# A change to a kernel

A Trainium2 kernel in raw Bass. Each change is traced through the code before it is run; then its result is given, and at the end why.

## The inputs

From the reference program:

~~~python
kernel_name = 'mk_audio_tower_d1_tok_audfeat512_r4_8d91f5'
~~~

The reference program's inputs, by name, type and shape:

~~~text
x: float32 [64, 196, 96]
L0_tok_kv_w: float32 [1152, 96]
L0_tok_kv_g: float32 [1152]
L0_tok_kv_b: float32 [1152]
L0_tok_kv_m: float32 [1152]
L0_tok_kv_v: float32 [1152]
L0_tok_q_w: float32 [384, 96]
L0_tok_q_g: float32 [384]
L0_tok_q_b: float32 [384]
L0_tok_q_m: float32 [384]
L0_tok_q_v: float32 [384]
L0_tok_proj_w: float32 [128, 768]
L0_tok_proj_g: float32 [128]
L0_tok_proj_b: float32 [128]
L0_tok_proj_m: float32 [128]
L0_tok_proj_v: float32 [128]
L0_tok_attention_biases: float32 [12, 196]
L0_tok_bias_idxs: int32 [49, 196]
L0_attn_W_Q: float32 [128, 128]
L0_attn_W_K: float32 [128, 128]
L0_attn_W_V: float32 [128, 128]
L0_attn_W_G: float32 [128, 128]
L0_attn_W_O: float32 [128, 128]
L0_attn_gn_weight: float32 [128]
L0_attn_gn_bias: float32 [128]
L0_ffn_gate_w: float32 [128, 16]
L0_ffn_w1: float32 [16, 128, 512]
L0_ffn_b1: float32 [16, 512]
L0_ffn_w2: float32 [16, 512, 128]
L0_ffn_b2: float32 [16, 128]
L0_ffn_sw1: float32 [128, 512]
L0_ffn_sb1: float32 [512]
L0_ffn_sw2: float32 [512, 128]
L0_ffn_sb2: float32 [128]
~~~

## The kernel

This version passes the check below. Parts that the changes do not touch are left out, as marked.

~~~python
import math
from contextlib import ExitStack
import numpy as np
import concourse.bass as bass
from concourse import mybir
F32 = mybir.dt.float32
BF16 = mybir.dt.bfloat16
I32 = mybir.dt.int32
ALU = mybir.AluOpType
ACT = mybir.ActivationFunctionType
AX = mybir.AxisListType
ds = bass.ds
B, RES, STRIDE = 64, 14, 2
N = RES * RES
# ... lines 15 to 25 left out
T2 = 2 * NQ
# ... lines 27 to 30 left out
TG = 4
NG = NP // TG
GT = TG * T2
E = 16
HID = 512
HC = HID // 128
CAP = T // E
TH = CAP // 2
EC = 8
ROW = D + E
SA, SB_ = -(-CAP // 16), 16
SLOTS = SA * SB_
RING = 4
EG = 8
def chunk_rows(c):
    return min(CR, ROWS - c * CR)
def build(nc, d, out):
    with ExitStack() as ctx:
        tok_scope = ExitStack()
        scope = [ctx]
        def sb(name, shape, dt=F32):
            return scope[0].enter_context(nc.sbuf_tensor(name, shape, dt))
        def sem(name):
            return ctx.enter_context(nc.semaphore(name))
        bank = [ctx.enter_context(nc.psum_tensor(f"bank{k}", [128, 512], F32)) for k in range(8)]
        s_bank, t_bank, m_bank = bank[0:3], bank[3:5], bank[5:8]
        prob_rows = nc.dram_tensor("prob_rows", [T, ROW], F32).ap()
        list_d = nc.dram_tensor("list_scratch", [E, SLOTS], F32).ap()
        bias_d = nc.dram_tensor("bias_scratch", [3, H, NQ * N], F32).ap()
        ident = sb("ident", [128, 128])
        w_q, w_k, w_o = (sb(n, [D, D]) for n in ("w_q", "w_k", "w_o"))
        w_vg = sb("w_vg", [D, 2 * D])
        head_mask = sb("head_mask", [D, RH])
        decay = sb("decay", [T2, RH, T2])
        gn_w, gn_b = sb("gn_w", [T2, D]), sb("gn_b", [T2, D])
        gate_w = sb("gate_w", [D, E])
        sw1, sw2 = sb("sw1", [D, HID]), sb("sw2", [128, HC, D])
        sb1, sb2 = sb("sb1", [128, HC]), sb("sb2", [T2, D])
        same_expert = sb("same_expert", [128, 128])
        before = sb("before", [128, 128])
        iota_slot = sb("iota_slot", [T2, SB_])
# ... lines 72 to 77 stand in the diff
        bias_cols = sb("bias_cols", [HALF, 2, H])
        q_w = sb("q_w", [KD, H, C])
        k_w = sb("k_w", [KD, H, C])
        par_qk = sb("par_qk", [KD, 4, 2 * H])
        s_qk = sb("s_qk", [KD, 2, 2 * H])
        q_aug = sb("q_aug", [KD, H, CA])
        k_aug = sb("k_aug", [KD, H, CA])
        qk_mat = sb("qk_mat", [CA, H, CA])
        par_v = sb("par_v", [128, 4, DH + D])
        s_v = sb("s_v", [128, 2, DH + D])
        v_w = sb("v_w", [C, DH])
        v_aug = sb("v_aug", [CA, H, VD + 1])
        proj = sb("proj", [128, DH // 128, D])
        idx_f = sb("idx_f", [HALF, 2, 7 * N], I32)
        onehot = [sb(f"onehot{p}", [HALF, 2, 7 * N], BF16) for p in range(2)]
        bias_rest = sb("bias_rest", [HALF, 2, H])
        bias_parts = sb("bias_parts", [HALF, 2, 3, 32], BF16)
        bias_out = sb("bias_out", [96, 2, 7 * N])
        bias_neg = sb("bias_neg", [CR, CH, N])
        bias_low = sb("bias_low", [CR, 2, CH, N])
        x_t = [sb(f"x_t{p}", [CA, 2 * N]) for p in range(2)]
        x_n = [sb(f"x_n{p}", [HALF, 4, CA]) for p in range(2)]
        g_t = sb("g_t", [CA, 2, ROWS])
        probs = sb("probs", [CR, 2, CH, N])
        neg_max = sb("neg_max", [CR, 2, CH])
        p_t = sb("p_t", [HALF, 2, ROWS])
        px_t = sb("px_t", [CA, H, T2])
        o_rec = sb("o_rec", [T2, 2, H // 2])
        o_sb = sb("o_sb", [T2, DH])
        o_u = sb("o_u", [T2, DH])
        o_a = sb("o_a", [T2, DH])
        three = sb("three", [T2, 1])
# ... lines 110 to 121 left out
        stats2 = sb("stats2", [T2, TG, 6])
        mean_var2 = sb("mean_var2", [T2, TG, 2])
        mean_all, rstd_all = sb("mean_all", [T2, NP]), sb("rstd_all", [T2, NP])
        hn = [sb(f"hn{p}", [T2, TG, D]) for p in range(2)]
        ret_scope = ExitStack()
        scope[0] = ret_scope
        ln_t = sb("ln_t", [D, GT])
        k_t = sb("k_t", [D, GT])
        v_sb = sb("v_sb", [T2, TG, D])
        gate_all = sb("gate_all", [T2, NP, D])
        q_heads = [sb(f"q_heads{p}", [D, RH, T2]) for p in range(2)]
        sc_tmp = sb("sc_tmp", [T2, RH // 2, T2])
        sc = [sb(f"sc{p}", [T2, RH, T2]) for p in range(2)]
        ret = sb("ret", [T2, TG * RH, RD])
        ret_c = sb("ret_c", [T2, TG * RH, RD])
        ret_sq = sb("ret_sq", [T2, TG * RH, RD])
        ret_n = sb("ret_n", [T2, TG, D])
        gmean = sb("gmean", [T2, TG * RH])
        gstd = sb("gstd", [T2, TG * RH])
        z = [sb(f"z{p}", [T2, TG, D]) for p in range(2)]
        z_t = [sb(f"z_t{p}", [D, GT]) for p in range(2)]
        ret_scope.close()
        scope[0] = ctx
        prob_j = sb("prob_j", [T2, TG, E * EC])
        xp = sb("xp", [128, GT])
        thr = sb("thr", [128, 1], I32)
        digit = sb("digit", [128, 2, 3], I32)
        cand, mask, flip = (sb(n, [128, 3], I32) for n in ("cand", "mask", "flip"))
        cnt = sb("cnt", [128, 3])
        above, equal, scan_e, sel, scan_s = (sb(n, [128, GT]) for n in ("above", "equal", "scan_e", "sel", "scan_s"))
        col = sb("col", [128, 4])
        hid = [sb(f"hid{p}", [128, HC, GT]) for p in range(2)]
# ... lines 154 to 159 stand in the diff
        hot_b = sb("hot_b", [T2, TG, EC, E, SB_], BF16)
        list_t = sb("list_t", [EG * SA, 2, EG, SB_])
        list_s = sb("list_s", [EG * SA, 2, SB_])
        list_r = sb("list_r", [2 * E, TH])
        idx_all = sb("idx_all", [TH, 2 * E], I32)
        idx2 = [sb(f"idx2{p}", [TH, 2], I32) for p in range(RING)]
        tok = [[sb(f"tok{p}{s}", [TH, ROW]) for s in range(2)] for p in range(RING)]
        tok_t = [sb(f"tok_t{p}", [D, CAP]) for p in range(2)]
        w1 = [sb(f"w1{p}", [D, HID]) for p in range(RING)]
        w2 = [sb(f"w2{p}", [128, HC, D]) for p in range(RING)]
        b1 = [sb(f"b1{p}", [128, HC]) for p in range(RING)]
        b2 = [sb(f"b2{p}", [TH, D]) for p in range(RING)]
        ehid = [sb(f"ehid{p}", [128, HC, CAP]) for p in range(2)]
        y = [[sb(f"y{p}{s}", [TH, D]) for s in range(2)] for p in range(RING)]
        small_in, wts2_in = sem("small_in"), sem("wts2_in")
        names = ("step ln_step gn_step stat_step var_ready std_ready ln_ready lt_ready lt_copied q_ready k_ready k_copied vg_ready vg_copied qm_made "
# ... lines 176 to 189 stand in the diff
        tok_in = [sem(f"tok_in{p}") for p in range(RING)]
        ew_in = [sem(f"ew_in{p}") for p in range(RING)]
        out_rows = out.rearrange("(i p) c -> p i c", p=T2)
        const_in = sem("const_in")
        wts_in = sem("wts_in")
        idx_in = [sem(f"idx_in{p}") for p in range(2)]
        bias_back = sem("bias_back")
        bias_stored = [sem(f"bias_stored{p}") for p in range(2)]
        ones_set = sem("ones_set")
        x_in = [sem(f"x_in{p}") for p in range(2)]
        set_dve = sem("set_dve")
        set_act = sem("set_act")
        bank_read, parts_done = sem("bank_read"), sem("parts_done")
        mat_ready = sem("mat_ready")
        mat_copied = sem("mat_copied")
        hot_made = sem("hot_made")
        bias_mm = sem("bias_mm")
        bias_copied = sem("bias_copied")
        g_ready, g_copied = sem("g_ready"), sem("g_copied")
        s_ready, s_taken = sem("s_ready"), sem("s_taken")
        ttr_done, exp_done = sem("ttr_done"), sem("exp_done")
        t_ready, pt_copied = sem("t_ready"), sem("pt_copied")
        px_ready, px_copied = sem("px_ready"), sem("px_copied")
        o_ready, o_read, o_rec_done = sem("o_ready"), sem("o_read"), sem("o_rec_done")
        u_ready, a_ready = sem("u_ready"), sem("a_ready")
        at_ready, at_copied = sem("at_ready"), sem("at_copied")
        h_ready, h_copied = sem("h_ready"), sem("h_copied")
        dve_waited, pool_waited = sem("dve_waited"), sem("pool_waited")
        idx_flat = d["idx"].rearrange("q k -> (q k)")
        W7 = 7 * N
        def row_of_h(g):
            return h_all[:, g, :]
        with nc.Block() as block:
            @block.sync
            def _(sp):
# ... lines 225 to 251 left out
                for part, o in ((0, bias_neg[:]), (1, bias_low[:, 0]), (2, bias_low[:, 1])):
                    flat = bias_d[part].rearrange("h (q k) -> (h q) k", k=N)
                    sp.dma_start(o[:, 0:CH - 1, :], flat[0:(CH - 1) * CR].rearrange("(c p) k -> p c k", p=CR)).then_inc(bias_back, 16)
                    sp.dma_start(o[0:chunk_rows(CH - 1), CH - 1, :], flat[(CH - 1) * CR:ROWS]).then_inc(bias_back, 16)
                for o, n in ((w_q, "w_q"), (w_k, "w_k"), (w_vg, "w_vg"), (w_o, "w_o"), (head_mask, "head_mask"), (decay, "decay"),
                             (gate_w, "gate_w"), (sw1, "sw1"), (sw2, "sw2"), (sb1, "sb1"), (same_expert, "same_expert"),
                             (before, "before"), (iota_slot, "iota_slot"), (tok_col, "tok_col"), (tile_num, "tile_num"), (diag, "diag")):
# ... lines 259 to 280 left out
                sp.wait_ge(list_done, 1)
                sp.dma_start(list_d.rearrange("(g e) (a b) -> (e a) g b", g=2, a=SA), list_s[:]).then_inc(list_out, 16)
# ... lines 283 to 291 left out
            def _(pool):
# ... lines 293 to 297 left out
                    nc.gpsimd.memset(x_n[p][:, :, C:CA], 1.0).then_inc(ones_set, 1)
                pool.wait_ge(h_copied, NP)
                pool.wait_ge(wts2_in, WTS2)
                def decay_b(g, u, first=False):
                    k = TG * g + u
                    pool.wait_ge(sb_copied, k + 1)
                    if not (first and u < 2):
                        pool.wait_ge(pv_ready, k - 1)
                    nc.gpsimd.tensor_tensor(sc[u % 2][:, RH // 2:RH, :], sc_tmp[:], decay[:, RH // 2:RH, :], ALU.mult).then_inc(sb_done, 1)
                def squares(g):
                    pool.wait_ge(c_ready, g + 1)
                    nc.gpsimd.tensor_tensor(ret_sq[:], ret_c[:], ret_c[:], ALU.mult).then_inc(sq_ready, 1)
                def gate_input(g):
                    pool.wait_ge(gn_ready, g + 1)
                    nc.gpsimd.tensor_tensor(ret_n[:], ret_n[:], gn_w[:].unsqueeze(1).to_broadcast([T2, TG, D]), ALU.mult).then_inc(pool_step, 1)
                    pool.wait_ge(pool_step, 2 * g + 1)
                    nc.gpsimd.tensor_tensor(ret_n[:], ret_n[:], gn_b[:].unsqueeze(1).to_broadcast([T2, TG, D]), ALU.add).then_inc(pool_step, 1)
                    pool.wait_ge(pool_step, 2 * g + 2)
                    zg = gate_all[:, ds(TG * g, TG), :]
                    nc.gpsimd.tensor_tensor(zg, ret_n[:], zg, ALU.add).then_inc(z_done, 1)
                for u in range(TG):
                    decay_b(0, u, first=True)
                with pool.Fori(1, NG) as g:
                    decay_b(g, 0)
                    decay_b(g, 1)
                    squares(g - 1)
                    decay_b(g, 2)
                    decay_b(g, 3)
                    gate_input(g - 1)
                squares(NG - 1)
                gate_input(NG - 1)
                with pool.Fori(0, NG // 2) as j:
# ... lines 330 to 335 stand in the diff
                pool.wait_ge(sb2_added, 1)
                with pool.Fori(0, NG // 2) as j:
                    for p in range(2):
                        add_residual(2 * j + p, p)
                def gather(e, p):
                    nc.gpsimd.tensor_copy(idx2[p][:, 0:1], idx_all[:, ds(e, 1)])
                    nc.gpsimd.tensor_copy(idx2[p][:, 1:2], idx_all[:, ds(e + E, 1)]).then_inc(idx_copied, 1)
                    pool.wait_ge(idx_copied, e + 1)
                    pool.sem_inc(pool_waited, 1)
                    for s in range(2):
                        nc.gpsimd.indirect_dma_start(out=tok[p][s][:], out_offset=None, in_=prob_rows,
                                                     in_offset=bass.IndirectOffsetOnAxis(ap=idx2[p][:, s:s + 1], axis=0)).then_inc(tok_in[p], 16)
                pool.wait_ge(table_out, 16)
                pool.wait_ge(lr_done, 1)
                for e in range(RING - 1):
                    gather(e, e)
                for p in range(2):
                    pool.wait_ge(out_sent[p], 16 * NG // 2)
                def before_scattered(e):
                    if not (isinstance(e, int) and e == 0):
                        pool.wait_ge(scattered, 32 * e)
                def scatter(e, p):
                    pool.wait_ge(y_done, 2 * e + 2)
                    pool.sem_inc(pool_waited, 1)
                    for s in range(2):
                        nc.gpsimd.indirect_dma_start(out=out, out_offset=bass.IndirectOffsetOnAxis(ap=idx2[p][:, s:s + 1], axis=0),
                                                     in_=y[p][s][:], in_offset=None, compute_op=ALU.add).then_inc(scattered, 16)
                def step_expert(e, p):
                    before_scattered(e)
                    gather(e + RING - 1, (p - 1) % RING)
                    scatter(e, p)
                for e in range(RING):
# ... lines 368 to 376 left out
            def _(act):
                for k in range(7):
                    if k >= 2:
                        act.wait_ge(bias_stored[k % 2], 48 * (k // 2))
                    for n in range(4):
                        act.wait_ge(bias_mm, 4 * k + n + 1)
                        last = nc.scalar.mul(bias_out[:, k % 2, n * 343:(n + 1) * 343], s_bank[n % 2][0:96, 0:343], -1.0)
# ... lines 384 to 503 left out
                    if not first:
                        act.wait_ge(lg_ready, g - 1)
                    nc.scalar.copy(hn_g[p][:], bank[2 * p][:, 0:GT]).then_inc(hng_copied, 1)
                    nc.scalar.copy(hn_t[:, ds(GT * g, GT)], bank[2 * p][:, 0:GT]).then_inc(hnt_copied, 1)
                def take_logits(g, p):
                    act.wait_ge(lg_ready, g + 1)
                    nc.scalar.copy(logit[:, ds(TG * g, TG), :], bank[1 + 2 * p][0:T2, 0:TG * E].rearrange("p (u e) -> p u e", u=TG)).then_inc(lg_done, 1)
                copy_hnt(0, 0, True)
                copy_hnt(1, 1, True)
                take_logits(0, 0)
                with act.Fori(1, NG // 2) as j:
                    for p in range(2):
                        copy_hnt(2 * j + p, p)
                        take_logits(2 * j + p - 1, 1 - p)
                take_logits(NG - 1, 1)
                act.wait_ge(lx_ready, 1)
                nc.scalar.activation(logit[:], logit[:], ACT.Exp).then_inc(le_ready, 1)
                def gelu_shared(g, p, first=False):
                    for c in range(HC):
                        act.wait_ge(sh_ready, HC * g + c + 1)
                        if c == 0 and not first:
                            act.wait_ge(shy_ready, g - 1)
                        nc.scalar.activation(hid[p][:, c, :], bank[c][:, 0:GT], ACT.Gelu_apprx_tanh, bias=sb1[:, c:c + 1]).then_inc(sh_gelu, 1)
                def take_shared(g, p, first=False):
                    act.wait_ge(shy_ready, g + 1)
                    if not first:
                        act.wait_ge(out_sent[p], 16 * ((g - p) // 2) if isinstance(g, int) else 8 * (g - p))
                    nc.scalar.copy(out_g[p][:], bank[5 + 2 * p][0:T2, :].rearrange("p (u c) -> p u c", u=TG)).then_inc(shy_taken, 1)
                for g in range(2):
                    gelu_shared(g, g, True)
                    take_shared(g, g, True)
                with act.Fori(1, NG // 2) as j:
# ... lines 536 to 541 stand in the diff
                def gelu_expert(e, p):
                    for c in range(HC):
                        act.wait_ge(eh_ready, 2 * e + c // 2 + 1)
                        nc.scalar.activation(ehid[p % 2][:, c, :], bank[1 + c // 2][:, (c % 2) * CAP:(c % 2 + 1) * CAP], ACT.Gelu_apprx_tanh,
                                             bias=b1[p][:, c:c + 1]).then_inc(eh_gelu, 1)
                copy_tt(0, 0)
                with act.Fori(0, E // RING - 1) as j:
                    for p in range(RING):
                        gelu_expert(RING * j + p, p)
                        copy_tt(RING * j + p + 1, 1 - p % 2)
                for p in range(RING - 1):
                    gelu_expert(E - RING + p, p)
                    copy_tt(E - RING + p + 1, 1 - p % 2)
                gelu_expert(E - 1, RING - 1)
            @block.vector
            def _(dve):
                done = [0]
                def setup(ins):
                    done[0] += 1
                    ins.then_inc(set_dve, 1)
                    return done[0]
                def hot(k):
                    dve.wait_ge(idx_in[k % 2], 16 * (k // 2 + 1))
                    if k >= 2:
                        dve.wait_ge(bias_mm, 4 * (k - 1))
                    nc.vector.tensor_scalar(onehot[k % 2][:, 0, :], idx_f[:, k % 2, :], iota_off[:, 0:1], None, ALU.is_equal)
                    nc.vector.tensor_scalar(onehot[k % 2][:, 1, :], idx_f[:, k % 2, :], iota_off[:, 1:2], None, ALU.is_equal).then_inc(hot_made, 1)
                dve.wait_ge(const_in, 32)
                nc.vector.memset(bias_parts[:], 0.0).then_inc(parts_done, 1)
                dve.wait_ge(parts_done, 1)
                nc.vector.tensor_copy(bias_parts[:, :, 0, 0:H], bias_cols[:]).then_inc(parts_done, 1)
                dve.wait_ge(parts_done, 2)
# ... lines 574 to 580 left out
                for k in range(3):
                    hot(k)
# ... lines 583 to 585 left out
                for n, (s, par) in enumerate(((s_qk, par_qk), (s_v, par_v))):
                    dve.wait_ge(set_act, n + 1)
                    dve.wait_ge(set_dve, setup(nc.vector.reciprocal(s[:, 0, :], s[:, 0, :])))
                    dve.wait_ge(set_dve, setup(nc.vector.tensor_tensor(s[:, 0, :], s[:, 0, :], par[:, 0, :], ALU.mult)))
                    dve.wait_ge(set_dve, setup(nc.vector.tensor_tensor(s[:, 1, :], s[:, 0, :], par[:, 2, :], ALU.mult)))
                    dve.wait_ge(set_dve, setup(nc.vector.tensor_tensor(s[:, 1, :], par[:, 1, :], s[:, 1, :], ALU.subtract)))
                    hot(3 + n)
                for o, w, n in ((q_aug, q_w, 0), (k_aug, k_w, H)):
                    setup(nc.vector.tensor_tensor(o[:, :, 0:C], w[:], s_qk[:, 0, n:n + H].unsqueeze(2).to_broadcast([KD, H, C]), ALU.mult))
                    setup(nc.vector.tensor_copy(o[:, :, C], s_qk[:, 1, n:n + H]))
                dve.wait_ge(set_dve, done[0])
                setup(nc.vector.tensor_scalar(q_aug[:], q_aug[:], -(KD ** -0.5), None, ALU.mult))
                hot(5)
                setup(nc.vector.tensor_tensor(v_aug[0:C, :, 0:VD], v_w[:].rearrange("c (h e) -> c h e", h=H),
                                              s_v[0:C, 0, 0:DH].rearrange("c (h e) -> c h e", h=H), ALU.mult))
# ... lines 601 to 603 left out
                setup(nc.vector.tensor_tensor(proj[:], proj[:], s_v[:, 0, DH:DH + D].unsqueeze(1).to_broadcast([128, DH // 128, D]), ALU.mult))
                dve.wait_ge(set_dve, done[0])
                setup(nc.vector.tensor_scalar(proj[:], proj[:], 1.0 / 6.0, None, ALU.mult))
                setup(nc.vector.memset(three[:], 3.0))
                assert done[0] == SETUP_STEPS
                hot(6)
# ... lines 610 to 612 left out
                def add_bias(k, kp, first=False, chunks=range(CH)):
                    if not first and 0 in chunks:
                        dve.wait_ge(t_ready, 3 * k - 3)
                    for c in chunks:
# ... lines 617 to 620 left out
                        ins = nc.vector.tensor_tensor_reduce(
                            out=probs[0:m, kp, c, :], in0=s_bank[c // 2][0:m, (c % 2) * N:(c % 2 + 1) * N],
                            in1=bias_neg[0:m, c, :], scale=1.0, scalar=3.0e38, op0=ALU.add, op1=ALU.min,
# ... lines 624 to 636 left out
                def take_o(i, first=False):
                    for a in range(2):
# ... lines 639 to 644 left out
                        nc.vector.tensor_tensor(o_sb[:, a * 6 * VD:(a + 1) * 6 * VD].rearrange("p (h e) -> p h e", h=6),
                                                o[:, :, 0:VD], o_rec[:, a, :].unsqueeze(2).to_broadcast([T2, 6, VD]), ALU.mult).then_inc(o_read, 1)
                def take_h(i):
                    dve.wait_ge(h_ready, i + 1)
                    nc.vector.tensor_tensor(row_of_h(i), m_bank[2][0:T2, 0:D], s_v[0:T2, 1, DH:DH + D], ALU.add).then_inc(h_copied, 1)
                def hard_swish(i, first=False):
# ... lines 651 to 653 left out
                    nc.vector.scalar_tensor_tensor(out=o_a[:], in0=o_u[:], scalar=6.0, in1=o_sb[:], op0=ALU.min, op1=ALU.mult).then_inc(a_ready, 1)
# ... lines 655 to 679 left out
                for part in range(2):
                    nc.vector.tensor_tensor(bias_neg[:, 0:CH - 1], bias_neg[:, 0:CH - 1], bias_low[:, part, 0:CH - 1], ALU.add).then_inc(parts_done, 1)
                    m = chunk_rows(CH - 1)
                    nc.vector.tensor_tensor(bias_neg[0:m, CH - 1], bias_neg[0:m, CH - 1], bias_low[0:m, part, CH - 1], ALU.add).then_inc(parts_done, 1)
# ... lines 684 to 704 left out
                def normalise(g, first=False):
# ... lines 706 to 710 left out
                    for u in range(TG):
                        ins = nc.vector.tensor_scalar(ln[:, u, :], h_all[:, ds(TG * g + u, 1), :].rearrange("p a c -> p (a c)"),
                                                      mean_var[:, u, 0:1], rstd[:, u:u + 1], ALU.subtract, ALU.mult)
                    ins.then_inc(ln_ready, 1)
                def group_norm_a(g):
                    dve.wait_ge(ret_copied, g + 1)
                    nc.vector.tensor_reduce(gmean[:], ret[:], AX.X, ALU.add).then_inc(gn_step, 1)
                    dve.wait_ge(gn_step, GN1 * g + 1)
                    nc.vector.tensor_scalar(gmean[:], gmean[:], 1.0 / RD, None, ALU.mult).then_inc(gn_step, 1)
                    dve.wait_ge(gn_step, GN1 * g + 2)
                    nc.vector.tensor_tensor(ret_c[:], ret[:], gmean[:].unsqueeze(2).to_broadcast([T2, TG * RH, RD]), ALU.subtract).then_inc(c_ready, 1)
                def group_norm_b(g):
                    dve.wait_ge(sq_ready, g + 1)
                    nc.vector.tensor_reduce(gstd[:], ret_sq[:], AX.X, ALU.add).then_inc(gn_step, 1)
                    dve.wait_ge(gn_step, GN1 * g + 3)
                    nc.vector.tensor_scalar(gstd[:], gstd[:], 1.0 / RD, EPS, ALU.mult, ALU.add).then_inc(gvar_ready, 1)
                def group_norm_c(g, first=False):
# ... lines 728 to 732 left out
                    nc.vector.tensor_tensor(ret_n[:].rearrange("p u (h r) -> p (u h) r", h=RH), ret_c[:],
                                            gstd[:].unsqueeze(2).to_broadcast([T2, TG * RH, RD]), ALU.mult).then_inc(gn_ready, 1)
                def spread_q(g, u, first=False):
# ... lines 736 to 740 left out
                    nc.vector.tensor_tensor(q_heads[u % 2][:], bank[1][:, u * T2:(u + 1) * T2].unsqueeze(1).to_broadcast([D, RH, T2]),
                                            head_mask[:].unsqueeze(2).to_broadcast([D, RH, T2]), ALU.mult).then_inc(qm_made, 1)
                def decay_a(g, u, first=False):
# ... lines 744 to 747 left out
                    nc.vector.tensor_tensor(sc[u % 2][:, 0:RH // 2, :], bank[5][0:T2, 0:GT].rearrange("p (h t) -> p h t", h=TG),
                                            decay[:, 0:RH // 2, :], ALU.mult).then_inc(sa_done, 1)
# ... lines 750 to 781 left out
                def residual(g, p):
                    dve.wait_ge(wo_ready, g + 1)
                    hg = h_all[:, ds(TG * g, TG), :]
                    nc.vector.tensor_tensor(hg, bank[1 + 2 * p][0:T2, :].rearrange("p (u c) -> p u c", u=TG), hg, ALU.add).then_inc(h2_done, 1)
# ... lines 786 to 810 left out
                def second_norm(g, p, first=False):
# ... lines 812 to 814 left out
                    for u in range(TG):
                        ins = nc.vector.tensor_scalar(hn[p][:, u, :], h_all[:, ds(TG * g + u, 1), :].rearrange("p a c -> p (a c)"),
                                                      mean_all[:, ds(TG * g + u, 1)], rstd_all[:, ds(TG * g + u, 1)], ALU.subtract, ALU.mult)
# ... lines 818 to 825 left out
                def then(ins):
                    m[0] += 1
                    ins.then_inc(step, 1)
                    dve.wait_ge(step, m[0])
                dve.wait_ge(lg_done, NG)
                then(nc.vector.tensor_reduce(lmax[:], logit[:], AX.X, ALU.max))
                nc.vector.tensor_tensor(logit[:], logit[:], lmax[:].unsqueeze(2).to_broadcast([T2, NP, E]), ALU.subtract).then_inc(lx_ready, 1)
                dve.wait_ge(le_ready, 1)
                then(nc.vector.tensor_reduce(lsum[:], logit[:], AX.X, ALU.add))
                then(nc.vector.reciprocal(lsum[:], lsum[:]))
                dve.wait_ge(rows_copied, NG)
                nc.vector.tensor_tensor(rows[:, :, D:ROW], logit[:], lsum[:].unsqueeze(2).to_broadcast([T2, NP, E]), ALU.mult).then_inc(pr_ready, 1)
# ... lines 838 to 845 left out
                then(nc.vector.tensor_copy(xp[:], bank[4][:, 0:GT]))
                nc.vector.tensor_tensor(h_all[:], h_all[:], sb2[:].unsqueeze(1).to_broadcast([T2, NP, D]), ALU.add).then_inc(sb2_added, 1)
                n_steps = m[0]
                SEARCH = 7
                def search(q, base):
                    nc.vector.tensor_tensor(cand[:], thr[:].to_broadcast([128, 3]), digit[:, 0, :], ALU.bitwise_or).then_inc(step, 1)
                    dve.wait_ge(step, base + 1)
                    for k, hits in enumerate((above, equal, sel)):
                        ins = nc.vector.tensor_scalar(hits[:], xp[:], cand[:, k:k + 1].bitcast(F32), None, ALU.is_ge, ALU.add, accum_out=cnt[:, k:k + 1])
                    ins.then_inc(cnt_ready, 1)
                    dve.wait_ge(tot_ready, q + 1)
                    nc.vector.tensor_scalar(mask[:], bank[6][:, 0:3], CAP - 0.5, -1.0, ALU.is_ge, ALU.mult).then_inc(step, 1)
                    dve.wait_ge(step, base + 2)
                    nc.vector.tensor_tensor(flip[:], mask[:], digit[:, 1, :], ALU.bitwise_and).then_inc(step, 1)
                    dve.wait_ge(step, base + 3)
                    nc.vector.tensor_tensor(thr[:], thr[:], flip[:, 0:1], ALU.bitwise_xor).then_inc(step, 1)
                    nc.vector.tensor_tensor(flip[:, 1:2], flip[:, 1:2], flip[:, 2:3], ALU.bitwise_xor).then_inc(step, 1)
                    nc.vector.tensor_scalar(digit[:], digit[:], 2, None, ALU.logical_shift_right).then_inc(step, 1)
                    dve.wait_ge(step, base + 5)
                    nc.vector.tensor_tensor(thr[:], thr[:], flip[:, 1:2], ALU.bitwise_xor).then_inc(step, 1)
                    dve.wait_ge(step, base + 7)
                for q in range(2):
                    search(q, n_steps + SEARCH * q)
                with dve.Fori(1, NG) as g:
                    for q in range(2):
                        search(2 * g + q, n_steps + SEARCH * (2 * g + q))
                m[0] += 2 * SEARCH * NG
                t_f = thr[:].bitcast(F32)
                nc.vector.tensor_scalar(above[:], xp[:], t_f, None, ALU.is_gt, ALU.add, accum_out=col[:, 0:1])
                then(nc.vector.tensor_scalar(equal[:], xp[:], t_f, None, ALU.is_equal))
                then(nc.vector.tensor_tensor_scan(scan_e[:], equal[:], equal[:], 0.0, ALU.add, ALU.bypass))
                nc.vector.tensor_copy(col[:, 1:2], scan_e[:, GT - 1:GT]).then_inc(col_ready, 1)
                dve.wait_ge(off_ready, 1)
                then(nc.vector.tensor_scalar(col[:, 2:3], bank[6][:, 8:9], -1.0, float(CAP), ALU.mult, ALU.add))
                then(nc.vector.tensor_tensor(col[:, 2:3], col[:, 2:3], bank[6][:, 16:17], ALU.subtract))
                then(nc.vector.scalar_tensor_tensor(out=sel[:], in0=scan_e[:], scalar=col[:, 2:3], in1=equal[:], op0=ALU.is_le, op1=ALU.mult))
                then(nc.vector.tensor_tensor(sel[:], sel[:], above[:], ALU.add))
                then(nc.vector.tensor_tensor_scan(scan_s[:], sel[:], sel[:], 0.0, ALU.add, ALU.bypass))
                nc.vector.tensor_copy(col[:, 3:4], scan_s[:, GT - 1:GT]).then_inc(col_ready, 1)
                dve.wait_ge(off_ready, 2)
                then(nc.vector.tensor_scalar(col[:, 2:3], bank[6][:, 24:25], -256.0, None, ALU.add))
# ... lines 887 to 910 stand in the diff
                nc.vector.tensor_copy(idx_all[:], bank[6][0:TH, 0:2 * E]).then_inc(lr_done, 1)
                def take_y(e, p, first=False):
                    dve.wait_ge(ey_ready, e + 1)
                    dve.wait_ge(ew_in[p], 64 * (e // RING + 1) if isinstance(e, int) else 16 * (e - p) + 64)
                    if not first:
                        dve.wait_ge(scattered, 32 * (e - RING + 1))
                    for s in range(2):
                        nc.vector.tensor_tensor(y[p][s][:], bank[3][0:TH, s * D:(s + 1) * D], b2[p][:], ALU.add).then_inc(ey_taken, 1)
                    for s in range(2):
                        dve.wait_ge(ey_taken, 2 * e + s + 1)
                        nc.vector.tensor_scalar(y[p][s][:], y[p][s][:], tok[p][s][:, ds(D + e, 1)], None, ALU.mult).then_inc(y_done, 1)
                for e in range(RING):
                    take_y(e, e, first=True)
                with dve.Fori(1, E // RING) as j:
                    for p in range(RING):
                        take_y(RING * j + p, p)
            @block.tensor
            def _(pe):
                pe.wait_ge(parts_done, 6)
                for k in range(7):
                    pe.wait_ge(hot_made, k + 1)
                    for n in range(4):
                        if 4 * k + n >= 2:
                            pe.wait_ge(bank_read, 4 * k + n - 1)
                        for s in range(2):
                            ins = nc.tensor.matmul(s_bank[n % 2][0:96, 0:343], bias_parts[:, s].rearrange("p a b -> p (a b)"),
                                                   onehot[k % 2][:, s, n * 343:(n + 1) * 343], start=(s == 0), stop=(s == 1))
                        ins.then_inc(bias_mm, 1)
                pe.wait_ge(set_dve, SETUP_STEPS)
                for h in range(H):
                    ins = nc.tensor.matmul(m_bank[h // 4][0:CA, (h % 4) * CA:(h % 4 + 1) * CA], q_aug[:, h, :], k_aug[:, h, :], start=True, stop=True)
                    if h % 4 == 3:
# ... lines 943 to 1081 left out
                def scores(g, u, first=False):
# ... lines 1083 to 1086 left out
                    for a, (taken, ready) in enumerate(((sa_done, sa_ready), (sb_copied, sb_ready))):
                        if not (first and u == 0):
                            pe.wait_ge(taken, k)
                        nc.tensor.matmul(bank[5 + a][0:T2, 0:GT], k_t[:, u * T2:(u + 1) * T2], q_heads[u % 2][:, 4 * a:4 * a + 4, :],
                                         start=True, stop=True).then_inc(ready, 1)
# ... lines 1092 to 1182 left out
                ins.then_inc(xp_ready, 1)
                def shared(g, p, first=False):
                    def total(q):
                        pe.wait_ge(cnt_ready, 2 * g + q + 1)
                        nc.tensor.matmul(bank[6][:, 0:3], same_expert[:], cnt[:], start=True, stop=True).then_inc(tot_ready, 1)
                    for c in range(HC):
                        if not first:
                            pe.wait_ge(sh_gelu, HC * (g - 1) + c + 1)
                        nc.tensor.matmul(bank[c][:, 0:GT], sw1[:, c * 128:(c + 1) * 128], hn_t[:, ds(GT * g, GT)], start=True, stop=True).then_inc(sh_ready, 1)
                    total(0)
                    pe.wait_ge(sh_gelu, HC * g + HC)
                    if not first:
                        pe.wait_ge(shy_taken, g)
                    for u in range(TG):
                        for c in range(HC):
                            ins = nc.tensor.matmul(bank[5 + 2 * p][0:T2, u * D:(u + 1) * D], hid[p][:, c, u * T2:(u + 1) * T2], sw2[:, c, :],
                                                   start=(c == 0), stop=(c == HC - 1))
                    ins.then_inc(shy_ready, 1)
                    total(1)
                pe.wait_ge(xp_ready, 1)
                shared(0, 0, first=True)
                shared(1, 1)
                with pe.Fori(1, NG // 2) as j:
                    for p in range(2):
                        shared(2 * j + p, p)
                pe.wait_ge(col_ready, 1)
                nc.tensor.matmul(bank[6][:, 8:9], same_expert[:], col[:, 0:1], start=True, stop=True)
                nc.tensor.matmul(bank[6][:, 16:17], before[:], col[:, 1:2], start=True, stop=True).then_inc(off_ready, 1)
                pe.wait_ge(col_ready, 2)
                nc.tensor.matmul(bank[6][:, 24:25], before[:], col[:, 3:4], start=True, stop=True).then_inc(off_ready, 1)
                pe.wait_ge(slot_ready, 1)
# ... lines 1214 to 1226 stand in the diff
                ins.then_inc(list_ready, 1)
                pe.wait_ge(list_in, 32)
                nc.tensor.transpose(bank[6][0:TH, 0:2 * E], list_r[:], ident[0:2 * E, 0:2 * E]).then_inc(lr_ready, 1)
                def turn_tok(e, p):
                    pe.wait_ge(tok_in[p], 32 * (e // RING + 1) if isinstance(e, int) else (32 // RING) * (e - p) + 32)
                    for s in range(2):
                        ins = nc.tensor.transpose(bank[0][:, s * TH:(s + 1) * TH], tok[p][s][:, 0:D], ident[0:TH, 0:TH])
                    ins.then_inc(tt_ready, 1)
                def hidden(e, p, first=False):
                    pe.wait_ge(ew_in[p], 64 * (e // RING + 1) if isinstance(e, int) else 16 * (e - p) + 64)
                    pe.wait_ge(tt_copied, e + 1)
                    for c in range(HC):
                        if not first and c % 2 == 0:
                            pe.wait_ge(eh_gelu, HC * (e - 1) + c + 2)
                        ins = nc.tensor.matmul(bank[1 + c // 2][:, (c % 2) * CAP:(c % 2 + 1) * CAP], w1[p][:, c * 128:(c + 1) * 128], tok_t[p % 2][:],
                                               start=True, stop=True)
                        if c % 2:
                            ins.then_inc(eh_ready, 1)
                def output(e, p, first=False):
                    pe.wait_ge(eh_gelu, HC * e + HC)
                    if not first:
                        pe.wait_ge(ey_taken, 2 * e)
                    for s in range(2):
                        for c in range(HC):
                            ins = nc.tensor.matmul(bank[3][0:TH, s * D:(s + 1) * D], ehid[p % 2][:, c, s * TH:(s + 1) * TH], w2[p][:, c, :],
                                                   start=(c == 0), stop=(c == HC - 1))
                    ins.then_inc(ey_ready, 1)
                turn_tok(0, 0)
                hidden(0, 0, first=True)
                turn_tok(1, 1)
                hidden(1, 1)
# ... lines 1258 to 1275 left out
def constants():
# ... lines 1277 to 1283 left out
    same = r[:, None] // EC == r[None, :] // EC
    return {
# ... lines 1286 to 1289 left out
        "iota_slot": np.tile(np.arange(SB_, dtype=f), (T2, 1)),
        "tok_col": np.arange(T2, dtype=f)[:, None],
        "tile_num": np.tile((TG * np.arange(EC)[None, :] + np.arange(TG)[:, None]).astype(f)[None], (T2, 1, 1)),
        "diag": np.repeat((np.arange(EG * SA)[:, None] // SA == np.arange(EG)[None, :]).astype(f)[:, :, None], SB_, 2),
    }
def kernel(**inputs):
# ... lines 1296 to 1302 left out
    arrays = {
# ... lines 1304 to 1317 left out
        "sw2": a["L0_ffn_sw2"].reshape(HC, 128, D).transpose(1, 0, 2),
        "sb1": a["L0_ffn_sb1"].reshape(HC, 128).T, "sb2": a["L0_ffn_sb2"],
        "w1": a["L0_ffn_w1"], "w2": a["L0_ffn_w2"].reshape(E, HC, 128, D).transpose(0, 2, 1, 3),
        "b1": a["L0_ffn_b1"].reshape(E, HC, 128).transpose(0, 2, 1), "b2": a["L0_ffn_b2"],
# ... lines 1322 to 1335 left out
~~~

## The check

Each version is built for the chip and then run in the instruction-level simulator with its race detector on. The run must end, and the outputs must be finite and agree with the reference within bounds. A version can fail by a data race, a semaphore race, a deadlock, NaN or inf, wrong values, a read of memory that it has not written, or a refusal by the build. The simulator fills memory that was never written with NaN and refuses most reads of bytes that still belong to an earlier tile. The race detector takes semaphore waits and drains, with what follows from them, as order. Queue order serves between TensorE's matmuls and transposes, except in the row-tile case below; on another engine it does not order a compute instruction's write after an earlier compute instruction's read, whatever the distance. It also counts as data races, when nothing orders them, two engines on one PSUM bank and 32-partition quadrant, reads included; two matmuls from different row tiles of one tiling mode into one bank and quadrant; and two Pool instructions in which different Q7 cores both read or both write the same 16 partitions, the cores being counted from each operand's start partition. A wait on an engine's compute instruction covers its earlier compute instructions. Most reads of SBUF or PSUM bytes last written under another tensor's name are refused, padding included.

## Change 1, to the kernel above

~~~diff
--- before.py
+++ after.py
@@ -72,6 +72,8 @@
         tok_col = sb("tok_col", [T2, 1])
         tile_num = sb("tile_num", [T2, TG, EC])
         diag = sb("diag", [EG * SA, EG, SB_])
+        iota_bf = sb("iota_bf", [T2, SB_], BF16)
+        tile_bf = sb("tile_bf", [T2, TG, EC], BF16)
         h_all = sb("h_all", [T2, NP, D])
         scope[0] = tok_scope
         iota_off = sb("iota_off", [HALF, 2])
@@ -154,6 +156,7 @@
         out_g = [sb(f"out_g{p}", [T2, TG, D]) for p in range(2)]
         slot = sb("slot", [T2, TG, 128], I32)
         slot_a, slot_b = sb("slot_a", [T2, TG, 128], I32), sb("slot_b", [T2, TG, 128], I32)
+        slot_ah, slot_bh = sb("slot_ah", [T2, TG, 128], BF16), sb("slot_bh", [T2, TG, 128], BF16)
         hot_a = sb("hot_a", [T2, TG, EC, E, SA], BF16)
         hot_at = sb("hot_at", [T2, TG, EC, E, SA], BF16)
         hot_ap = sb("hot_ap", [T2, TG, EC, E, SA], BF16)
@@ -176,14 +179,14 @@
                  "sa_ready sb_ready sb_copied sa_done sb_done pv_ready ret_copied c_ready sq_ready gvar_ready gstd_ready gn_ready "
                  "pool_step z_done zs_ready zt_ready zt_copied wo_ready h2_done stats_done sb2_added l_var l_std hn_ready hnt_ready hnt_copied hng_copied "
                  "rows_copied lg_ready lg_done lx_ready le_ready pr_ready xp_ready xp_copied sh_ready sh_gelu shy_ready shy_taken out_ready "
-                 "cnt_ready tot_ready col_ready off_ready slot_ready slot_taken hot_ready list_ready list_done lr_ready lr_done "
+                 "cnt_ready tot_ready col_ready off_ready slot_ready slot_taken hot_ready made place_ready tables_made list_ready list_done lr_ready lr_done "
                  "table_out list_out list_in idx_copied tt_ready tt_copied eh_ready eh_gelu ey_ready ey_taken y_done "
                  "scattered").split()
         (step, ln_step, gn_step, stat_step, var_ready, std_ready, ln_ready, lt_ready, lt_copied, q_ready, k_ready, k_copied, vg_ready, vg_copied, qm_made,
          sa_ready, sb_ready, sb_copied, sa_done, sb_done, pv_ready, ret_copied, c_ready, sq_ready, gvar_ready, gstd_ready, gn_ready,
          pool_step, z_done, zs_ready, zt_ready, zt_copied, wo_ready, h2_done, stats_done, sb2_added, l_var, l_std, hn_ready, hnt_ready, hnt_copied, hng_copied,
          rows_copied, lg_ready, lg_done, lx_ready, le_ready, pr_ready, xp_ready, xp_copied, sh_ready, sh_gelu, shy_ready, shy_taken, out_ready,
-         cnt_ready, tot_ready, col_ready, off_ready, slot_ready, slot_taken, hot_ready, list_ready, list_done, lr_ready, lr_done,
+         cnt_ready, tot_ready, col_ready, off_ready, slot_ready, slot_taken, hot_ready, made, place_ready, tables_made, list_ready, list_done, lr_ready, lr_done,
          table_out, list_out, list_in, idx_copied, tt_ready, tt_copied, eh_ready, eh_gelu, ey_ready, ey_taken, y_done,
          scattered) = (sem(n) for n in names)
         out_sent = [sem(f"out_sent{p}") for p in range(2)]
@@ -330,6 +333,8 @@
                     for p in range(2):
                         pool.wait_ge(hn_ready, 2 * j + p + 1)
                         nc.gpsimd.tensor_copy(rows[:, ds(TG * (2 * j + p), TG), 0:D], hn[p][:]).then_inc(rows_copied, 1)
+                nc.gpsimd.tensor_copy(iota_bf[:], iota_slot[:]).then_inc(tables_made, 1)
+                nc.gpsimd.tensor_copy(tile_bf[:], tile_num[:]).then_inc(tables_made, 1)
                 def add_residual(g, p):
                     pool.wait_ge(shy_taken, g + 1)
                     nc.gpsimd.tensor_tensor(out_g[p][:], out_g[p][:], h_all[:, ds(TG * g, TG), :], ALU.add).then_inc(out_ready, 1)
@@ -536,6 +541,9 @@
                     for p in range(2):
                         gelu_shared(2 * j + p, p)
                         take_shared(2 * j + p, p)
+                for j in range(TG):
+                    act.wait_ge(made, 2 * j + 1)
+                    nc.scalar.mul(hot_ap[:, j].rearrange("p c e a -> p c (e a)"), hot_a[:, j].rearrange("p c e a -> p c (e a)"), tok_col[:, 0:1]).then_inc(place_ready, 1)
                 def copy_tt(e, p):
                     act.wait_ge(tt_ready, e + 1)
                     nc.scalar.copy(tok_t[p][:], bank[0][:, 0:CAP]).then_inc(tt_copied, 1)
@@ -887,24 +895,32 @@
                 nc.vector.scalar_tensor_tensor(out=scan_e[:], in0=scan_s[:], scalar=col[:, 2:3], in1=sel[:], op0=ALU.add, op1=ALU.mult).then_inc(slot_ready, 1)
                 dve.wait_ge(slot_taken, 1)
                 then(nc.vector.tensor_scalar(slot[:], bank[4][0:T2, :].rearrange("p (j m) -> p j m", j=TG), 255.0, None, ALU.add))
-                nc.vector.tensor_scalar(slot_a[:], slot[:], 4, None, ALU.logical_shift_right)
+                nc.vector.tensor_scalar(slot_a[:], slot[:], 4, None, ALU.logical_shift_right).then_inc(step, 1)
+                m[0] += 1
                 then(nc.vector.tensor_scalar(slot_b[:], slot[:], SB_ - 1, None, ALU.bitwise_and))
-                for j in range(TG):
-                    for o, a, w in ((hot_a, slot_a, SA), (hot_b, slot_b, SB_)):
+                nc.vector.tensor_copy(slot_ah[:], slot_a[:]).then_inc(step, 1)
+                m[0] += 1
+                then(nc.vector.tensor_copy(slot_bh[:], slot_b[:]))
+                def one_hot(j):
+                    for o, a, w in ((hot_a, slot_ah, SA), (hot_b, slot_bh, SB_)):
                         nc.vector.tensor_tensor(o[:, j], a[:, j, :].rearrange("p (e c) -> p c e", e=E).unsqueeze(3).to_broadcast([T2, EC, E, w]),
-                                                iota_slot[:, 0:w].unsqueeze(1).unsqueeze(1).to_broadcast([T2, EC, E, w]), ALU.is_equal).then_inc(step, 1)
-                m[0] += 2 * TG
-                dve.wait_ge(step, m[0])
-                for j in range(TG):
-                    flat = hot_a[:, j].rearrange("p c e a -> p c (e a)")
-                    nc.vector.tensor_scalar(hot_ap[:, j].rearrange("p c e a -> p c (e a)"), flat, tok_col[:, 0:1], None, ALU.mult)
-                    nc.vector.tensor_tensor(hot_at[:, j].rearrange("p c e a -> p c (e a)"), flat,
-                                            tile_num[:, j, :].unsqueeze(2).to_broadcast([T2, EC, E * SA]), ALU.mult).then_inc(hot_ready, 1)
+                                                iota_bf[:, 0:w].unsqueeze(1).unsqueeze(1).to_broadcast([T2, EC, E, w]), ALU.is_equal).then_inc(made, 1)
+                def times_tile(j):
+                    dve.wait_ge(made, 2 * j + 1)
+                    nc.vector.tensor_tensor(hot_at[:, j].rearrange("p c e a -> p c (e a)"), hot_a[:, j].rearrange("p c e a -> p c (e a)"),
+                                            tile_bf[:, j, :].unsqueeze(2).to_broadcast([T2, EC, E * SA]), ALU.mult).then_inc(hot_ready, 1)
+                dve.wait_ge(tables_made, 2)
+                one_hot(0)
+                for j in range(1, TG):
+                    one_hot(j)
+                    times_tile(j - 1)
+                times_tile(TG - 1)
                 dve.wait_ge(list_ready, 1)
-                lb = bank[5][0:EG * SA, :].rearrange("p (g k m) -> p g k m", g=2, k=2)
-                lt = list_t[:].rearrange("p g e b -> p g (e b)")
-                then(nc.vector.tensor_scalar(lt, lb[:, :, 1, :], float(T2), None, ALU.mult))
-                then(nc.vector.tensor_tensor(lt, lb[:, :, 0, :], lt, ALU.add))
+                for g in range(2):
+                    then(nc.vector.tensor_scalar(list_t[:, g].rearrange("p e b -> p (e b)"), bank[2 * g + 1][0:EG * SA, 0:128], float(T2), None, ALU.mult))
+                for g in range(2):
+                    lt = list_t[:, g].rearrange("p e b -> p (e b)")
+                    then(nc.vector.tensor_tensor(lt, bank[2 * g][0:EG * SA, 0:128], lt, ALU.add))
                 then(nc.vector.tensor_tensor(list_t[:], list_t[:], diag[:].unsqueeze(1).to_broadcast([EG * SA, 2, EG, SB_]), ALU.mult))
                 nc.vector.tensor_reduce(list_s[:], list_t[:].rearrange("p g e b -> p g b e"), AX.X, ALU.add).then_inc(list_done, 1)
                 dve.wait_ge(lr_ready, 1)
@@ -1214,13 +1230,14 @@
                 for j in range(TG):
                     ins = nc.tensor.transpose(bank[4][0:T2, j * 128:(j + 1) * 128], scan_e[:, j * T2:(j + 1) * T2], ident[:])
                 ins.then_inc(slot_taken, 1)
-                pe.wait_ge(hot_ready, TG)
-                pe.wait_ge(shy_taken, NG)
-                for g in range(2):
-                    for k, hot in enumerate((hot_ap, hot_at)):
-                        for j in range(TG):
+                pe.wait_ge(sh_gelu, HC * NG)
+                for j in range(TG):
+                    pe.wait_ge(made, 2 * j + 2)
+                    for k, (hot, ready) in enumerate(((hot_ap, place_ready), (hot_at, hot_ready))):
+                        pe.wait_ge(ready, j + 1)
+                        for g in range(2):
                             for c in range(EC):
-                                ins = nc.tensor.matmul(bank[5][0:EG * SA, (2 * g + k) * 128:(2 * g + k + 1) * 128],
+                                ins = nc.tensor.matmul(bank[2 * g + k][0:EG * SA, 0:128],
                                                        hot[:, j, c, g * EG:(g + 1) * EG, :].rearrange("p e a -> p (e a)"),
                                                        hot_b[:, j, c, g * EG:(g + 1) * EG, :].rearrange("p e b -> p (e b)"),
                                                        start=(j == 0 and c == 0), stop=(j == TG - 1 and c == EC - 1))
~~~

### Trace

1. The diff, in order.
 - Two persistent SBUF tensors, `iota_bf` (32 B per partition) and `tile_bf` (64 B).
 - `slot_ah`, `slot_bh`, 1024 B each, in the late region.
 - Semaphores `made`, `place_ready`, `tables_made`, added to the name string and the tuple.
 - Pool: two copies incrementing `tables_made`, before `add_residual`.
 - ACT: four multiplies writing `hot_ap`, incrementing `place_ready`.
 - DVE: the slot steps gain step counts and bf16 copies; one-hots and tile products are pipelined; the list evacuation reads four banks.
 - PE: list matmuls move from `bank[5]` to `bank[2 * g + k]`, j outermost; waits change.

2. Names and sizes. Both lists insert `made place_ready tables_made` after `hot_ready`, in the same order, so each name unpacks to its own semaphore. From RES 14 and STRIDE 2, taking NQ as 49: T2 = 98, GT = 392, D = 128, CAP = 196, SA = 13, EG*SA = 104. Growth is about 2.1 KiB. Lines left out hold other allocations, so no total can be formed. Nothing printed suggests the limit is met.

3. Are `iota_slot` and `tile_num` in SBUF when Pool copies them? Pool executed `pool.wait_ge(wts2_in, WTS2)` before `decay_b` reads `decay`. `decay`, `iota_slot`, `tok_col` and `tile_num` stand in one load loop. The increment inside that loop is left out, but one loop body serves all of them, so the wait that makes `decay` safe covers these. Both constants have T2 rows, so all partitions are written. Both copies start at partition 0 on input and output, so each Q7 core stays on its own partitions.

4. Can the Pool placement stall a cycle? The copies follow the `rows_copied` loop, which needs `hn_ready` from DVE. DVE waits `tables_made` only much later. Pool then waits `sb2_added`, which DVE issues before the search. No cycle.

5. Step counting on DVE. Let m = M after `then(... slot ...)`. `slot_a` increments to M+1, then `m[0] += 1`; `then(slot_b)` reaches M+2 and waits M+2, which also covers `slot_a`. `slot_ah` gives M+3, `slot_bh` M+4 with a wait for M+4. Every increment of `step` here comes from DVE in order. The old `2 * TG` increments and `m[0] += 2 * TG` leave together. The wait they carried is replaced by waits on `made`.

6. Does bf16 keep the values? An unselected token has `scan_e` 0, so slot = 255: `slot_a` 15, `slot_b` 15. A selected one has slots 0 to 195, so `slot_a` 0 to 12. The column table for `hot_a` is 0 to 12, so 15 matches nothing. All of these, with `tok_col` up to 97 and tile numbers up to 31, are integers below 256 and exact in bf16. Each one-hot product is exact, and matmul sums are fp32.

7. `made` by hand. `one_hot(0)` gives 1 (hot_a) and 2 (hot_b); `one_hot(1)` 3 and 4; `one_hot(3)` 7 and 8. `times_tile(0)` waits 1, `times_tile(3)` waits 7: the hot_a increment of that j. ACT waits 1, 3, 5, 7, matching. PE waits 2, 4, 6, 8, covering hot_b. Is `tables_made` ahead of the first read of `iota_bf`? `dve.wait_ge(tables_made, 2)` precedes `one_hot(0)`, and `tile_bf` is the second copy.

8. ACT's new operand `tok_col[:, 0:1]` is a fp32 [98, 1] scale; the Trainium skill's ScalarE page allows a per-partition pointer scale. Input and output are SBUF bf16 of 8 by 208. Is ACT ordered after the load of `tok_col`? Chain: `made` from DVE, after `tables_made`, after Pool's `wts2_in`. That closes it. `hot_ap` may overlie freed scopes, but it is written only after `made`, late on DVE's chain, and `slot_ah` likewise follows `slot_taken`.

9. Does ACT's place before `copy_tt` deadlock? ACT needs `made`, which needs DVE past `slot_taken`, which needs PE past the shared loop and the column sums. PE's shared phase needs `sh_gelu` and `shy_taken`, both issued by ACT before the multiplies. DVE waits on no `place_ready`. PE waits `place_ready` j+1 and `hot_ready` j+1, reaching 4 each. The chain runs forward.

10. Banks 0 to 3: who used them last? The gelu reads `bank[c]`, c 0 to 3; PE waits `sh_gelu` HC*NG = 32, the total. The removed `shy_taken` wait guarded bank 5, which the list matmuls no longer write. The slot transposes are in bank 4 and DVE reads them there; `off` columns are in bank 6. No shared bank.

11. Accumulation. For j = 0, k = 0: g = 0 runs c 0 to 7 in bank 0, start at c = 0; g = 1 in bank 2. For k = 1, banks 1 and 3. For j = 1 to 3 no start; j = 3, c = 7 stops. Four groups are open at once, yet the skill's PSUM page says a start clears only the bits of its own bank and written quadrants, so no group loses its sum. K = 98, M = 104, N = 128 fit. The last matmul, in bank 3, carries `list_ready`.

12. Evacuation. `list_t[:, g]` = bank 2g+1 times 98, then plus bank 2g: tile times T2 plus column, the old formula. Every `then` waits, each instruction has one PSUM input, and g = 0, 1 fill all of `list_t`.

13. Could later PE writes to banks 0 to 3 race these DVE reads? `turn_tok`, `hidden` and `output` follow `pe.wait_ge(list_in, 32)` on PE. The store behind it waits `list_done`, issued after the DVE reads. The round trip back is partly left out, but `list_in` counts the reload of that stored list. Ordered.

14. No fault stands after these steps. The riskiest new access is the list accumulation into banks 0 to 3, closed by `pe.wait_ge(sh_gelu, HC * NG)` before it and `list_done` through `list_in` after it. The forecast is a pass; the remaining doubt lies in unprinted space and load lines.

Verdict before the run: it passes the check (chance of passing: 89 in 100).

### Result

The version passed the check.

## Why change 1 passed

A near version read memory that it had not written, or went out of bounds:

~~~text
RuntimeError: Attempt to read data for sbuf tensor hot_b (id: 128) accessed memory that's potentially conflicting with
  - p_t (line 52, 
~~~

From that version to this one:

~~~diff
--- before.py
+++ after.py
@@ -1233,4 +1233,5 @@
                 pe.wait_ge(sh_gelu, HC * NG)
                 for j in range(TG):
+                    pe.wait_ge(made, 2 * j + 2)
                     for k, (hot, ready) in enumerate(((hot_ap, place_ready), (hot_at, hot_ready))):
                         pe.wait_ge(ready, j + 1)
~~~

It holds at the operand `hot_b` of the list matmuls. `one_hot(j)` on the Vector engine makes `hot_a` first and `hot_b` second, each with `.then_inc(made, 1)`. So `made` is 2j+1 after `hot_a` and 2j+2 after `hot_b`. ACT waits only `act.wait_ge(made, 2 * j + 1)`, so `place_ready` reaching j+1 proves `hot_a` and `hot_ap`, not `hot_b`.

At j = 0 TensorE reads `hot_b` already at k = 0, when of `made`, `place_ready` and `hot_ready` it has waited only for `place_ready`. The `hot_ready` wait, which would cover `hot_b` through the earlier Vector instructions, comes at k = 1. For j from 1 on, the `hot_ready` wait of the previous j already covers it, since `one_hot(j)` stands before `times_tile(j - 1)`. `pe.wait_ge(made, 2 * j + 2)` closes this: for j = 0, 1, 2, 3 it asks 2, 4, 6, 8.

The near version differs only by lacking that line. Its message is a refused read of `hot_b`, whose bytes still conflict with `p_t`, an earlier tensor. The message does not print the reading instruction; by the order of the waits it is a k = 0 matmul of j = 0, started after `place_ready` and before `hot_b` was written.

The deciding rule is the check's: most reads of SBUF or PSUM bytes last written under another tensor's name are refused, here the list matmuls' read of `hot_b`, and a wait on a compute instruction covers that instruction, the earlier compute instructions on its engine and what follows from the waits that engine had passed, here ACT's wait for `made` at 2j+1. The code's order of the two increments does the rest. Whether the chip would return stale bytes there is not run.

The trace in hindsight. The forecast was right. Step 7 decided it: it counted the two increments per `one_hot` and closed `hot_b` with "PE waits 2, 4, 6, 8, covering hot_b". Step 14 ranked the bank accumulation as the riskiest access, while the near run failed at `hot_b`, which step 7 closed in a few words and without noting that `place_ready` does not cover it. Step 2 (space), step 3 (the increments of the loads) and step 13 (the list's round trip) rested partly on left-out lines; the pass settles those doubts for the build and the simulator only.

To carry over. When work is split over two engines and a consumer waits for the second engine's product, check for each other operand of that consumer whether this wait also covers its last write; here `place_ready` followed from the odd count of `made` and left `hot_b` to the even one.
